# A change to a kernel

A Trainium2 kernel in raw Bass. Each change is traced through the code before it is run; then its result is given, and at the end why.

## The inputs

From the reference program:

~~~python
kernel_name = 'mk_perceiver_d1_seqx_r8_f3d151'
~~~

The reference program's inputs, by name, type and shape:

~~~text
x: float32 [32, 32, 256]
ctx_512: float32 [32, 257, 64]
L0_xattn_Wq: float32 [2048, 256]
L0_xattn_w_kc_q: float32 [16, 128, 192]
L0_xattn_w_kc_kv: float32 [16, 128, 64]
L0_xattn_W_qr: float32 [16, 192, 64]
L0_xattn_W_kr: float32 [16, 64, 64]
L0_xattn_Wo: float32 [256, 2048]
L0_attn_wq_codes: float32 [256, 2048]
L0_attn_wq_scales: float32 [8, 2048]
L0_attn_bq: float32 [2048]
L0_attn_wk_codes: float32 [256, 2048]
L0_attn_wk_scales: float32 [8, 2048]
L0_attn_bk: float32 [2048]
L0_attn_wv_codes: float32 [256, 2048]
L0_attn_wv_scales: float32 [8, 2048]
L0_attn_bv: float32 [2048]
L0_attn_wo_codes: float32 [2048, 256]
L0_attn_wo_scales: float32 [64, 256]
L0_attn_bo: float32 [256]
L0_ffn_router_weight: float32 [64, 256]
L0_ffn_gate_up_proj: float32 [64, 256, 192]
L0_ffn_down_proj: float32 [64, 96, 256]
~~~

## The kernel

This version passes the check below. Parts that the changes do not touch are left out, as marked.

~~~python
import concourse.bass as bass
from concourse import mybir
from contextlib import ExitStack
B, S, D = 32, 32, 256
NL, DC, DQ, R = 257, 64, 192, 64
H, HD = 16, 128
F = H * HD
E, I, TOPK, CAP = 64, 96, 8, 128
P = 128
T = B * S // P
BT = P // S
DCH = D // P
HP = H // 2
# ... lines 14 to 16 left out
GH = 4
GROUPS = H // GH
# ... lines 19 to 28 left out
SS = ["wo", "hT", "q0", "q1", "q2", "q3", "k0", "rT", "k1", "k2", "log", "k3", "sc", "v0", "pos", "v1", "v2", "v3",
      "pv0", "pv1", "pv2", "pv3"]
BEFORE = ("wo", "rT", "log", "pos")
BEHIND = {0: ["wo0"], 1: ["wo1"], 2: ["wo2"], 3: ["hT", "wo3"], 4: ["q0"], 5: ["q1"], 6: ["q2", "q3"], 7: ["k0", "rT"],
          8: ["k1", "k2", "log"], 9: ["k3"], 10: ["sc"], 11: ["v0", "pos"], 12: ["v1"], 13: ["v2"], 14: ["v3"],
          15: ["pv0"], 16: ["pv1"], 17: ["pv2"], 18: ["pv3"]}
# ... lines 35 to 46 stand in the diff
SLINKS = NLINKS + 4
RLINKS = NLINKS + 12
NB = 8
FREE = 1
def build(nc, x, ctx_in, Wq, kcq, kckv, Wqr, Wkr, Wo_x, codes, scales, bq, bk, bv, bo, rw, gup, dnp,
# ... lines 52 to 55 left out
    with ctx:
        def sb(name, shape, dt=f32):
            return ctx.enter_context(nc.sbuf_tensor(name, shape, dt))
        def sem(name):
            return ctx.enter_context(nc.semaphore(name))
        bank = [ctx.enter_context(nc.psum_tensor(f"bank{n}", [P, 512], f32)) for n in range(8)]
# ... lines 62 to 67 stand in the diff
        iota_e = sb("iota_e", [P, E])
        spare_i = sb("spare_i", [P, 1], mybir.dt.int32)
        slot0 = sb("slot0", [P, E])
        X = sb("X", [P, T, D])
        M = sb("M", [P, DCH, H * DC])
        N = sb("N", [P, HP, D])
        Wh = sb("Wh", [P, 8, 2048], f16)
        Wl = sb("Wl", [P, 8, 2048], f16)
        bqk = sb("bqk", [P, 2, H])
        bvT = sb("bvT", [P, H])
        bvh = sb("bvh", [P, H], f16)
        bvl = sb("bvl", [P, H], f16)
        obias = sb("obias", [P, D])
# ... lines 81 to 107 left out
        SPACE = 4 * 2048 + 2 * 256 + 2 * 512 + 2 * 512
        space = sb("space", [P, SPACE])
        at = [0]
        def cut(n, parts=P):
# ... lines 112 to 128 left out
        at[0] = 0
# ... lines 130 to 132 left out
        oTh, oTl = (cut(H * P // 2).bitcast(f16).rearrange("p (h t) -> p h t", h=H) for _ in range(2))
        h2h, h2l = (cut(DCH * P // 2).bitcast(f16).rearrange("p (c t) -> p c t", c=DCH) for _ in range(2))
        h3T = cut(DCH * P).rearrange("p (c t) -> p c t", c=DCH)
        sS = cut(H * S).rearrange("p (h t) -> p h t", h=H)
        sT = cut(H * S).rearrange("p (h t) -> p h t", h=H)
        oh = cut(TOPK * E).rearrange("p (k e) -> p k e", k=TOPK)
# ... lines 139 to 144 stand in the diff
        rs2 = sb("rs2", [P, 2])
        smax = sb("smax", [P, H])
        ssum = sb("ssum", [P, H])
        sinv = sb("sinv", [P, H])
# ... lines 149 to 157 left out
        count = sb("count", [P, E], bf16)
        sv = sb("sv", [P, E])
        sv2 = sb("sv2", [P, E])
        slotf = sb("slotf", [P, TOPK])
        slot = sb("slot", [P, TOPK], u32)
# ... lines 163 to 171 stand in the diff
        hh = Wf[0:I, 768:1024].rearrange("p (n t) -> p n t", n=2)
        ye = Wf[:, 1024:2048].rearrange("p (n d) -> p n d", n=4)
# ... lines 174 to 181 stand in the diff
        w_in = [sem(f"w_in{n}") for n in range(NPB)]
        ew_in = [sem(f"expert_weights_in{n}") for n in range(NB)]
        xe_in = [sem(f"expert_rows_in{n}") for n in range(NB)]
# ... lines 185 to 193 stand in the diff
            "f_Q", "f_Q_copied", "f_M", "f_M_copied"))
        xf = [sem("x_filled0"), sem("x_filled1")]
        xd = [sem("x_drained0"), sem("x_drained1")]
        x_high = sem("x_high")
        x_link, r_link, n_link, sT_ready, h1_ready, rope_link, roped, scored, maxed, expd, transposed, pt_ready, summed, last_ready, on_ready = (
            sem(n) for n in ("x_link", "r_link", "n_link", "sT_ready", "h1_ready", "rope_link", "roped", "scored", "maxed", "expd", "transposed",
                             "pt_ready", "summed", "last_ready", "on_ready"))
        sf = [sem("s_filled0"), sem("s_filled1")]
        sd = [sem("s_drained0"), sem("s_drained1")]
        s_high, s_link, h2_ready, shifted, s_expd, diag_ready, h3_ready, top_ready, e_ready, mask_ready, slot_ready = (
            sem(n) for n in ("s_high", "s_link", "h2_ready", "shifted", "s_expd", "diag_ready", "h3_ready", "top_ready",
                             "e_ready", "mask_ready", "slot_ready"))
        e_t, e_tc, e_gu, e_silu, e_h, e_dn, e_ye = (sem(n) for n in (
            "e_transposed", "e_xT_ready", "e_gate_up", "e_silu", "e_hidden", "e_down", "e_out_ready"))
        y_link, y_ready = sem("y_link"), sem("y_ready")
        passed = sem("passed")
# ... lines 210 to 212 left out
        XBANK = (bank[4], bank[5])
        SBANK = (bank[6], bank[7])
# ... lines 215 to 217 left out
        def spos(name, j, more=1):
            name = name[:2] if name[:2] == "wo" else name
            n = SS.index(name)
            if name in BEFORE:
                j = j + 1
            return n % 2, j * (len(SS) // 2) + n // 2 + more
        def high_count(name, i):
            return (i if name in XNEXT else i + 1) * len(XSPLIT) + XSPLIT.index(name) + 1
        def wait_pos(e, sems, pos):
            e.wait_ge(sems[pos[0]], pos[1] + (FREE if sems in (xd, sd) else 0))
        def part_of(w, u):
            return w[:, u // 2, 1024 * (u % 2):1024 * (u % 2) + 1024]
        def q_halves(name, parity, half, src):
            a = 4 * (name == "qb")
            dst = q2[parity][DC * half:DC * half + DC, :, a:a + 4, :].rearrange("p b c s -> p c b s")
            return dst, src[DC * parity:DC * parity + DC, :].rearrange("p (c b s) -> p c b s", c=4, b=BT)
        @block.sync
        def _(e):
            def load_fold_first(g):
                half = g % 2
                hs = slice(g * GH, g * GH + GH)
# ... lines 239 to 241 left out
                for c in range(2):
                    e.dma_start(fqr[half][:, :, c], Wqr[hs, c * QC:(c + 1) * QC, :].rearrange("h q r -> q h r")).then_inc(rope_in[half], 16)
                e.dma_start(fkr[half], Wkr[hs].rearrange("h d r -> d h r")).then_inc(rope_in[half], 16)
                if g >= 2:
                    e.wait_ge(f_b, g - 1)
                e.dma_start(fkq[half], kcq[hs].rearrange("h k q -> k h q")).then_inc(fold_in[half], 16)
                for c in range(DCH):
                    e.dma_start(fWo[half][:, c], Wo_x[c * P:(c + 1) * P, fs].rearrange("p (h k) -> p h k", h=GH)).then_inc(fold_in[half], 16)
            def load_fold_rest(g):
                half = g % 2
                hs = slice(g * GH, g * GH + GH)
                fs = slice(g * GH * HD, (g + 1) * GH * HD)
                if g >= 2:
                    e.wait_ge(f_m, g - 1)
                e.dma_start(fkv[half], kckv[hs].rearrange("h k d -> k h d")).then_inc(rest_in[half], 16)
                e.dma_start(fWq[half], Wq[fs, :].rearrange("(h k) d -> k h d", h=GH)).then_inc(rest_in[half], 16)
            def load_part(u):
# ... lines 259 to 281 stand in the diff
                    e.dma_start(C[:, :, c, :], ctx_in[bs, c * P:(c + 1) * P, :].rearrange("b p d -> p b d")).then_inc(ctx_ld, 16)
# ... lines 283 to 304 stand in the diff
                e.dma_start(gu[:, n], gup[bass.ds(ex, 1)].rearrange("o (c p) f -> p (o c) f", p=P)).then_inc(ew_in[n], 16)
                e.dma_start(dn[:, n], dnp[bass.ds(ex, 1)].rearrange("o i d -> i (o d)")).then_inc(ew_in[n], 16)
# ... lines 307 to 313 left out
            e.wait_ge(h3_free, T + FREE)
# ... lines 315 to 333 left out
        def _(e):
            links = [0]
            def link(ins):
                links[0] += 1
                ins.then_inc(pool_link, 1)
                e.wait_ge(pool_link, links[0])
            link(e.memset(ident[:, :], 0.0))
            e.affine_select(out=ident[:, :], in_=ident[:, :], compare_op=ALU.not_equal, fill=1.0, base=0,
                            pattern=[[-1, P]], channel_multiplier=1).then_inc(consts, 1)
            link(e.memset(ones16[:, :], 1.0))
            e.affine_select(out=before[:, :], in_=ones16[:, :], compare_op=ALU.is_gt, fill=0.0, base=0,
                            pattern=[[1, P]], channel_multiplier=-1).then_inc(consts, 1)
            link(e.iota(iota_i[:, :], pattern=[[1, E]], base=0, channel_multiplier=0))
            link(e.tensor_copy(iota_e[:, :], iota_i[:, :]))
            e.tensor_scalar(slot0[:, :], iota_e[:, :], float(CAP), float(-NOSLOT), ALU.mult, ALU.add).then_inc(iotas, 1)
            link(e.iota(spare_i[:, :], pattern=[[0, 1]], base=B * S, channel_multiplier=1))
            link(e.memset(h3[:, 0:D + E], 0.0))
            e.tensor_copy(h3[:, D + E:ROW], spare_i[:, :]).then_inc(iotas, 1)
            e.wait_ge(tab_in, 16 * 2)
            def rope_products(i):
                if not isinstance(i, int) or i > 0:
                    e.wait_ge(roped, i * (2 * BT))
                e.wait_ge(ctx_ld, i * 48 + 48)
                half = DC // 2
                e.tensor_tensor(Ct[:, :, :, 0:half], C[:, :, :, half:DC],
                                sinT[:, :, 0:half].unsqueeze(1).to_broadcast([P, BT, 3, half]), ALU.mult).then_inc(rope_link, 1)
                e.tensor_tensor(Ct[:, :, :, half:DC], C[:, :, :, 0:half],
                                sinT[:, :, half:DC].unsqueeze(1).to_broadcast([P, BT, 3, half]), ALU.mult).then_inc(rope_link, 1)
                e.wait_ge(rope_link, i * 3 + 2)
                e.tensor_tensor(C[:, :, :, :], C[:, :, :, :],
                                cosT[:, :, :].unsqueeze(1).to_broadcast([P, BT, 3, DC]), ALU.mult).then_inc(rope_link, 1)
            def rope_sums(i, b):
# ... lines 366 to 369 left out
                for d in range(2):
                    e.tensor_tensor(Cr[:, b, :, d, :], C[:, b], Ct[:, b], ALU.add).then_inc(roped, 1)
            def last_rows(i, b):
# ... lines 373 to 375 left out
                e.tensor_tensor(On[:, b % 2], Cr[:, b, 2, 0, :].unsqueeze(1).to_broadcast([P, RB, DC]),
                                pr[:, RB * (b % 2):RB * (b % 2) + RB, NL - 1:NL].to_broadcast([P, RB, DC]),
                                ALU.mult).then_inc(last_ready, 1)
# ... lines 379 to 388 left out
            for b in range(BT):
# ... lines 390 to 396 stand in the diff
                if not last:
                    rope_products(i + 1)
                for b in range(BT):
                    last_rows(i, b)
                    if isinstance(i, int) and i == 0:
                        for r, u in TILE_PARTS.items():
# ... lines 403 to 411 left out
            e.wait_ge(w_done, PARTS)
            e.memset(diag[:, :, :], 0.0).then_inc(zeroed, 1)
            tile(1, None)
            e.wait_ge(zero_out, 16 * (E // 8 + NY))
# ... lines 416 to 421 left out
            def add_out(j, first):
                for n in range(NB):
# ... lines 424 to 427 left out
                    e.indirect_dma_start(Y[n % NY][:, :], bass.IndirectOffsetOnAxis(ap=etok[:, n % 4:n % 4 + 1], axis=0), ye[:, n % 4], None,
                                         bounds_check=YROWS - 1, oob_is_err=False, compute_op=ALU.add).then_inc(ye_out[n % 4], 16)
            add_out(0, True)
            with e.Fori(1, E // NB) as j:
                add_out(j, False)
# ... lines 433 to 443 stand in the diff
                    e.copy(fkqT[:, 2 * p:2 * p + 2], bank[p][0:QC, :].rearrange("p (h c d) -> p h c d", h=2, c=2)).then_inc(f_ta, 1)
                for p in range(2):
                    e.copy(fWoT[:, 2 * p:2 * p + 2], bank[5 + p][:, :].rearrange("p (h d) -> p h d", h=2)).then_inc(f_ta, 1)
                e.wait_ge(f_n, g + 1)
# ... lines 448 to 459 stand in the diff
                                h3[:, :].unsqueeze(1).to_broadcast([P, 8, ROW])).then_inc(zero_out, 16)
                else:
                    e.dma_start(Y[n - E // 8].rearrange("(a p) d -> p a d", p=P),
                                h3[:, 0:D].unsqueeze(1).to_broadcast([P, YROWS // P, D])).then_inc(zero_out, 16)
            def x_use(name, i):
                bk_, need = xpos(name, i)
                src = XBANK[bk_]
                e.wait_ge(xf[bk_], need)
                if name == "hT":
                    dst, s = h1T[:, :, :], src[:, 0:D].rearrange("p (c t) -> p c t", c=DCH)
                elif name in ("qa", "qb"):
                    for n in range(2):
                        dst, s = q_halves(name, n, n, src)
# ... lines 473 to 475 left out
                elif name[:2] == "kt":
                    e.copy(KTh[:, int(name[2]) % 2, 0:NL], src[:, 0:NL]).then_inc(x_high, 1)
                    return
                else:
                    b = int(name[2])
                    dst, s = cT[:, :, S * b:S * b + S], src[:, 0:D].rearrange("p (c t) -> p c t", c=HP)
                e.copy(dst, s).then_inc(xd[bk_], 1)
# ... lines 483 to 498 left out
            def s_use(name, j):
                bk_, need = spos(name, j)
# ... lines 501 to 525 left out
            def tile(i, j, m, last=False):
# ... lines 527 to 531 left out
                for r in range(STEPS):
                    if i is not None:
# ... lines 534 to 544 left out
                        if isinstance(i, int) and i == 1:
                            if r == 0:
                                e.wait_ge(iotas, 2)
# ... lines 548 to 557 left out
            e.wait_ge(zeroed, 2)
# ... lines 559 to 564 left out
            def expert_copy(ex, n):
                e.wait_ge(e_t, ex + 1)
                e.copy(xeT[:, n % 2], bank[n % 2][:, 0:D].rearrange("p (c t) -> p c t", c=DCH)).then_inc(e_tc, 1)
            def experts(j, last):
                for n in range(NB):
# ... lines 570 to 572 left out
                    e.activation(sg[:, n % 2], bank[2 + n % 2][0:I, 0:P], ACT.Silu).then_inc(e_silu, 1)
            expert_copy(0, 0)
            with e.Fori(0, E // NB - 1) as j:
                experts(j, False)
            experts(E // NB - 1, True)
# ... lines 578 to 585 stand in the diff
                done[which] = done.get(which, 0) + 1
                s, n = LINKS[which]
                ins.then_inc(s, 1)
                e.wait_ge(s, base * n + done[which])
            def root_guess(var, y, t, which, base):
                link(e.tensor_scalar(var, var, 1e-5, None, ALU.add), which, base)
# ... lines 592 to 604 left out
            def all_stats(half):
                if half == 0:
                    e.wait_ge(x_in, 16)
# ... lines 608 to 612 left out
                else:
# ... lines 614 to 616 left out
                    root_guess(var, y, t, "n", 0)
                    for _ in range(NEWTON):
# ... lines 619 to 627 stand in the diff
                    e.tensor_copy(fqrT[:, 2 * p:2 * p + 2], bank[2 + p][0:R, 0:4 * QC].rearrange("p (h c d) -> p h c d", h=2, c=2)).then_inc(f_td, 1)
                e.tensor_copy(fkrT, bank[4][0:R, 0:GH * DC].rearrange("p (h d) -> p h d", h=GH)).then_inc(f_td, 1)
            rope_copies(0)
            for g in range(GROUPS):
                left = list(range(PART0[g], PART0[g + 1]))
                e.wait_ge(f_g, g + 1)
# ... lines 634 to 649 stand in the diff
                src = X[:, bass.ds(t, 1), :].rearrange("p o d -> p (o d)")
                alone(e)
# ... lines 652 to 657 left out
            def norm_apply(dst, t, which, base, mv, rs, ready):
                src = X[:, bass.ds(t, 1), :].rearrange("p o d -> p (o d)")
                root_steps(mv[:, 1:2], rs[:, 0:1], rs[:, 1:2], which, base, range(1, NEWTON))
                e.tensor_scalar(dst[:, 0:D], src, mv[:, 0:1], rs[:, 0:1], ALU.subtract, ALU.mult).then_inc(ready, 1)
            def x_low(name, i):
                bk_, need = xpos(name, i)
# ... lines 664 to 673 left out
            def max_row(i, r):
                e.wait_ge(scored, i * ROWS + r + 1)
                s = r % (2 * RB)
                e.tensor_reduce(nmax[:, s:s + 1], bank[r % 2][:, 0:NL], AX.X, ALU.max, negate=True).then_inc(maxed, 1)
            def normalise(i, b):
# ... lines 679 to 684 left out
                e.tensor_tensor(On[:, b % 2], On[:, b % 2], rinv[:, s:s + RB].unsqueeze(2).to_broadcast([P, RB, DC]),
                                ALU.mult).then_inc(on_ready, 1)
            def x_out(i):
                bk_, need = xpos("out", i)
# ... lines 689 to 700 left out
            def s_use(name, j):
                bk_, need = spos(name, j)
# ... lines 703 to 723 left out
                elif name == "log":
                    e.wait_ge(sf[bk_], need)
                    e.tensor_copy(lg[:, :], src[:, 0:E]).then_inc(sd[bk_], 1)
                    e.wait_ge(sd[bk_], need + FREE)
                    alone(e)
                    link(e.max(top[:, :], lg[:, :]), "r", j)
                    e.tensor_scalar(ntop[:, :], top[:, 0:1], -1.0, None, ALU.mult).then_inc(top_ready, 1)
                    link(e.max_index(topi[:, :], top[:, :], lg[:, :]), "r", j)
                elif name == "pos":
                    e.wait_ge(sf[bk_], need)
                    link(e.tensor_tensor(sv[:, :], src[:, 0:E], slot0[:, :], ALU.add), "r", j)
                    e.scalar_tensor_tensor(sv2[:, :], src[:, 0:E], float(CAP), sv[:, :], ALU.is_lt, ALU.mult).then_inc(sd[bk_], 1)
                    e.wait_ge(sd[bk_], need + FREE)
                    link(e.tensor_tensor(count[:, :], count[:, :], mask[:, :], ALU.add), "r", j)
            def chosen(j):
# ... lines 739 to 741 left out
                with nc.allow_low_precision(reason="zeros and ones"):
                    e.tensor_reduce(mask[:, :], oh.rearrange("p k e -> p e k"), AX.X, ALU.add).then_inc(mask_ready, 1)
# ... lines 744 to 749 left out
            def place(j):
                link(e.tensor_tensor(oh2, oh, sv2[:, :].unsqueeze(1).to_broadcast([P, TOPK, E]), ALU.mult), "r", j)
                link(e.tensor_reduce(slotf[:, :], oh2, AX.X, ALU.add), "r", j)
                e.tensor_scalar(slot[:, :], slotf[:, :], float(NOSLOT), None, ALU.add).then_inc(slot_ready, 1)
            def self_out(j):
                bk_, need = spos("wo", j)
                src = SBANK[bk_]
                e.wait_ge(sf[bk_], need)
                src2 = X[:, bass.ds(j, 1), :].rearrange("p o d -> p (o d)")
                e.scalar_tensor_tensor(src2, src[:, 0:D], 1.0 / WS, src2, ALU.mult, ALU.add).then_inc(sd[bk_], 1)
# ... lines 760 to 765 stand in the diff
            def next_h1(i):
                e.tensor_scalar(h1[:, :], X[:, bass.ds(i, 1), :].rearrange("p o d -> p (o d)"),
                                mv0[:, bass.ds(i, 1), 0:1].rearrange("p o d -> p (o d)"), rs0[:, 0, bass.ds(i, 1)],
                                ALU.subtract, ALU.mult).then_inc(h1_ready, 1)
            def tile(i, j, m, last=False):
# ... lines 771 to 776 left out
                for r in range(STEPS):
                    if i is not None:
# ... lines 779 to 782 left out
                        for name in X_AT.get(r, ()):
                            if name in XSPLIT and name not in XNEXT:
                                x_low(name, i)
                            elif name in XSPLIT and not last:
                                x_low(name, i + 1)
# ... lines 788 to 794 stand in the diff
                    if j is not None and r == 1:
# ... lines 796 to 801 stand in the diff
                        self_out_norm(m)
                    uses(BEHIND.get(r, ()))
                    if j is not None and r == 11:
                        softmax_sum(j)
                    if j is not None and r == 12:
                        softmax_end(j)
                    if m is not None and r == 9:
                        chosen(m)
                    if m is not None and r == 14:
                        weigh(m)
                    if m is not None and r == 15:
                        place(m)
                assert i is None or done["x"] == XLINKS, done
                assert j is None or done["s"] == SLINKS, done
# ... lines 816 to 822 stand in the diff
            next_h1(0)
# ... lines 824 to 832 stand in the diff
            e.wait_ge(zeroed, 3)
            with e.Fori(1, T - 2) as j:
                tile(j + 1, j, j - 1)
            tile(T - 1, T - 2, T - 3, last=True)
            tile(None, T - 1, T - 2)
            tile(None, None, T - 1)
            def experts(j, first):
                for n in range(NB):
                    e.wait_ge(e_silu, j * NB + n + 1)
                    e.tensor_tensor(hh[:, n % 2], sg[:, n % 2], bank[2 + n % 2][0:I, P:2 * P], ALU.mult).then_inc(e_h, 1)
# ... lines 843 to 848 left out
            def weighted(m, ex):
                e.tensor_copy(etok[:, m % 4:m % 4 + 1], xe[:, m, D + E:ROW])
                e.tensor_scalar(ye[:, m % 4], bank[4 + m % 2][:, 0:D], xe[:, m, bass.ds(ex + D, 1)], None, ALU.mult).then_inc(e_ye, 1)
# ... lines 852 to 866 left out
        def _(e):
            for s in (xd[0], xd[1], sd[0], sd[1]):
                e.sem_inc(s, FREE)
            e.wait_ge(consts, 2)
# ... lines 871 to 878 stand in the diff
                    e.wait_ge(f_td, 3 * g)
                for h in range(GH):
                    for c in range(2):
                        e.transpose(bank[2 + h // 2][0:R, (2 * (h % 2) + c) * QC:(2 * (h % 2) + c + 1) * QC], fqr[g % 2][:, h, c, :], ident[0:QC, 0:QC])
                    ins = e.transpose(bank[4][0:R, h * DC:(h + 1) * DC], fkr[g % 2][:, h, :], ident[0:DC, 0:DC])
                ins.then_inc(f_a, 1)
            def transposes(g):
                e.wait_ge(fold_in[g % 2], 48 * (g // 2) + 48)
# ... lines 887 to 892 stand in the diff
                        e.transpose(bank[p][0:QC, o + c * P:o + (c + 1) * P], fkq[g % 2][:, h, c * QC:(c + 1) * QC], ident[:, :])
                        ins = e.transpose(bank[5 + p][:, o + c * P:o + (c + 1) * P], fWo[g % 2][:, c, h, :], ident[:, :])
# ... lines 895 to 897 left out
            for g in range(GROUPS):
# ... lines 899 to 901 left out
                for h in range(GH):
                    for c in range(2):
                        ins = e.matmul(bank[7][0:QC, (2 * h + c) * DC:(2 * h + c + 1) * DC], fqrT[:, h, c, :], fkrT[:, h, :], start=True, stop=True)
# ... lines 905 to 912 stand in the diff
                ins.then_inc(f_q, 1)
                e.wait_ge(rest_in[g % 2], 32 * (g // 2) + 32)
                for h in range(GH):
# ... lines 916 to 921 stand in the diff
                        ins = e.matmul(bank[7][:, c * 256 + h * DC:c * 256 + (h + 1) * DC], fWq[g % 2][:, h, c * P:(c + 1) * P], fQ[:, h, :], start=True, stop=True)
                ins.then_inc(f_m, 1)
                if g < GROUPS - 1:
                    transposes(g + 1)
            e.wait_ge(f_md, GROUPS)
            e.wait_ge(f_na, GROUPS)
            def split(dst, terms, first=True, last=True):
                for n, (ah, al, bh, bl) in enumerate(terms):
                    e.matmul(dst, ah, bh, start=first and n == 0, stop=False)
                    e.matmul(dst, ah, bl, start=False, stop=False)
                    ins = e.matmul(dst, al, bh, start=False, stop=last and n == len(terms) - 1)
                return ins
            def x_use(name, i):
                bk_, need = xpos(name, i)
                dst = XBANK[bk_]
                e.wait_ge(xd[bk_], need - 1 + FREE)
# ... lines 938 to 988 left out
            def s_use(name, j):
                bk_, need = spos(name, j)
                dst = SBANK[bk_]
# ... lines 992 to 998 left out
                elif name[0] in "qk":
                    wait_pos(e, sd, spos("hT", j))
# ... lines 1001 to 1005 left out
                elif name == "sc":
                    wait_pos(e, sd, spos("k3", j))
# ... lines 1008 to 1015 left out
                elif name[:2] == "pv":
                    e.wait_ge(diag_ready, j * 4 + 4)
                    wait_pos(e, sd, spos("v3", j))
# ... lines 1019 to 1021 left out
                elif name[:2] == "wo":
                    if name == "wo0":
                        wait_pos(e, sd, spos("pv3", j))
                    a = 4 * int(name[2])
                    ins = split(dst[:, 0:D], [(oTh[:, h, :], oTl[:, h, :], Wh[:, 6 + h // 8, (h % 8) * D:(h % 8 + 1) * D],
                                               Wl[:, 6 + h // 8, (h % 8) * D:(h % 8 + 1) * D]) for h in range(a, a + 4)],
                                first=a == 0, last=a == 12)
                elif name == "log":
                    wait_pos(e, sd, spos("rT", j))
                    for k in range(DCH):
                        ins = e.matmul(dst[:, 0:E], h3T[:, k, :], rwT[:, k, :], start=k == 0, stop=k == DCH - 1)
                elif name == "pos":
                    e.wait_ge(mask_ready, j + 1)
                    e.matmul(dst[:, 0:E], before[:, :], mask[:, :], start=True, stop=False)
# ... lines 1036 to 1041 stand in the diff
                e.sem_inc(sf[bk_], 1)
                e.sem_inc(sd[bk_], 1)
            def x_skip(name, i):
                bk_, need = xpos(name, i)
                e.wait_ge(xd[bk_], need - 1 + FREE)
                e.sem_inc(xf[bk_], 1)
                e.sem_inc(xd[bk_], 1)
            def tile(i, j, m, last=False):
                def uses(names):
                    for name in names:
# ... lines 1052 to 1063 stand in the diff
                            sum_row(i, r - 3)
                        for name in X_AT.get(r, ()):
                            if name not in XNEXT:
                                x_use(name, i)
                            elif not last:
                                x_use(name, i + 1)
                            else:
                                x_skip(name, i + 1)
                    uses(BEHIND.get(r, ()))
# ... lines 1073 to 1085 stand in the diff
            tile(T - 1, T - 2, T - 3, last=True)
            tile(None, T - 1, T - 2)
# ... lines 1088 to 1101 left out
            def expert_down(j, n, before_that):
# ... lines 1103 to 1105 left out
                e.matmul(bank[4 + n % 2][:, 0:D], hh[:, n % 2], dn[:, n], start=True, stop=True).then_inc(e_dn, 1)
# ... lines 1107 to 1153 left out
~~~

## The check

Each version is built for the chip and then run in the instruction-level simulator with its race detector on. The run must end, and the outputs must be finite and agree with the reference within bounds. A version can fail by a data race, a semaphore race, a deadlock, NaN or inf, wrong values, a read of memory that it has not written, or a refusal by the build. The simulator fills memory that was never written with NaN and refuses most reads of bytes that still belong to an earlier tile.

## Change 1, to the kernel above

~~~diff
--- before.py
+++ after.py
@@ -35,12 +35,12 @@
 WS = 16.0
 STEPS = ROWS + 5
 PARTS = 16
-FOLD_PARTS = (0, 0, 2, 3)
+FOLD_PARTS = (1, 2, 2, 2)
 PART0 = [sum(FOLD_PARTS[:g]) for g in range(GROUPS + 1)]
-TILE_PARTS = dict(zip((0, 2, 3, 5, 6, 8, 9, 11, 12, 14, 15), range(PART0[GROUPS], PARTS)))
-NPB = 6
-BUFFER = [u % 3 for u in range(PART0[GROUPS])]
-BUFFER += [(PART0[GROUPS] % 3 + n) % NPB for n in range(PARTS - PART0[GROUPS])]
+TILE_PARTS = dict(zip((0, 2, 3, 5, 6, 8, 9, 11, 12), range(PART0[GROUPS], PARTS)))
+EARLY = 3
+NPB = EARLY + PARTS - PART0[GROUPS]
+BUFFER = [u % EARLY for u in range(PART0[GROUPS])] + list(range(EARLY, NPB))
 NEWTON = 3
 NLINKS = 6 + 2 * NEWTON
 XLINKS = 2 * BT
@@ -62,6 +62,7 @@
         XE = nc.dram_tensor("expert_rows", [E * CAP, ROW], f32, kind="Internal").ap()
         Y = [nc.dram_tensor(f"expert_sums{n}", [YROWS, D], f32, kind="Internal").ap() for n in range(NY)]
         ident = sb("ident", [P, P])
+        pick = sb("pick", [P, P])
         before = sb("before", [P, P], bf16)
         ones16 = sb("ones16", [P, P], bf16)
         iota_i = sb("iota_i", [P, E], mybir.dt.int32)
@@ -139,6 +140,7 @@
         oh2 = cut(TOPK * E).rearrange("p (k e) -> p k e", k=TOPK)
         diag = sb("diag", [P, H, P])
         h2 = sb("h2", [P, D])
+        brows = h2[0:3 * H, 0:P]
         h3 = sb("h3", [P, ROW])
         st2 = sb("st2", [P, 6])
         mv2 = sb("mv2", [P, 2])
@@ -163,9 +165,10 @@
         ring = sb("ring", [P, NB * (DCH * 2 * I + D)])
         gu = ring[:, 0:NB * DCH * 2 * I].rearrange("p (n c f) -> p n c f", n=NB, c=DCH)
         dn = ring[0:I, NB * DCH * 2 * I:].rearrange("p (n d) -> p n d", n=NB)
-        parts = [t.rearrange("p (n f) -> p n f", n=2) for t in (
-            ring[:, 0:2048], ring[:, 2048:4096],
-            diag[:, :, :].rearrange("p a b -> p (a b)"), space[:, 0:2048], space[:, 2048:4096], space[:, 4096:6144])]
+        scl = ring[:, 0:4096]
+        flat_diag = diag[:, :, :].rearrange("p a b -> p (a b)")
+        parts = [ring[:, 4096:5120], flat_diag[:, 0:1024], flat_diag[:, 1024:2048]]
+        parts += [space[:, 1024 * n:1024 * n + 1024] for n in range(NPB - EARLY)]
         Wf = Wh[:, :, :].rearrange("p u f -> p (u f)").bitcast(f32)
         xeT = Wf[:, 0:512].rearrange("p (n c t) -> p n c t", n=2, c=DCH)
         sg = Wf[0:I, 512:768].rearrange("p (n t) -> p n t", n=2)
@@ -174,8 +177,8 @@
         xe = Wf[:, 2048:2048 + NB * ROW].rearrange("p (n d) -> p n d", n=NB)
         ysum = Wl[:, :, :].rearrange("p u f -> p (u f)").bitcast(f32)[:, 0:NY * T * D].rearrange("p (y t d) -> p y t d", y=NY, t=T)
         etok = sb("etok", [P, 4], u32)
-        x_in, tab_in, rw_in, bias_in, ctx_ld, zero_out = (sem(n) for n in (
-            "x_in", "tables_in", "router_in", "biases_in", "context_in", "zero_out"))
+        x_in, tab_in, rw_in, bias_in, obias_in, ctx_ld, zero_out = (sem(n) for n in (
+            "x_in", "tables_in", "router_in", "biases_in", "obias_in", "context_in", "zero_out"))
         rope_in = [sem("fold_rope_in0"), sem("fold_rope_in1")]
         fold_in = [sem("fold_in0"), sem("fold_in1")]
         rest_in = [sem("fold_rest_in0"), sem("fold_rest_in1")]
@@ -185,9 +188,10 @@
         ye_out = [sem(f"expert_out{n}") for n in range(4)]
         sums_in = [sem(f"sums_in{n}") for n in range(T // FC)]
         scat, h3_free, stored = sem("scattered"), sem("h3_free"), sem("stored")
-        consts, iotas, zeroed, pool_link, rw_t, rwT_ready, ob_mm, ob_ready, w_done = (sem(n) for n in (
-            "consts", "iotas", "zeroed", "pool_link", "router_transposed", "rwT_ready", "obias_summed",
-            "obias_ready", "w_done"))
+        consts, iotas, zeroed, pool_link, rw_t, rwT_ready, w_done = (sem(n) for n in (
+            "consts", "iotas", "zeroed", "pool_link", "router_transposed", "rwT_ready", "w_done"))
+        pick_ready = sem("pick_ready")
+        scales_in, w_scaled = sem("scales_in"), sem("scales_spread")
         w_mul, w_high, bv_split = sem("w_dequantised"), sem("w_high"), sem("bv_split")
         f_a, f_b, f_ta, f_td, f_g, f_gd, f_n, f_na, f_q, f_qd, f_m, f_md = (sem(n) for n in (
             "f_rope_transposed", "f_transposed", "f_act_copied", "f_dve_copied", "f_G", "f_G_copied", "f_N", "f_N_copied",
@@ -259,23 +263,22 @@
                 n = BUFFER[u]
                 if n in BUFFER[:u]:
                     e.wait_ge(w_done, max(v for v in range(u) if BUFFER[v] == n) + 1)
-                elif n >= 3:
+                elif n >= EARLY:
                     e.wait_ge(f_m, GROUPS)
                 w, c, o = u // 4, u % 4 // 2, 1024 * (u % 2)
                 to, here = parts[n], w_in[n]
                 if w < 3:
-                    e.dma_start(to[:, 0], codes[w][c * P:(c + 1) * P, o:o + 1024]).then_inc(here, 16)
-                    for q in range(4):
-                        e.dma_start(to[32 * q:32 * q + 32, 1],
-                                    scales[w][4 * c + q:4 * c + q + 1, o:o + 1024].to_broadcast([32, 1024])).then_inc(here, 16)
+                    e.dma_start(to, codes[w][c * P:(c + 1) * P, o:o + 1024]).then_inc(here, 16)
                 else:
                     hs = slice(4 * (u % 4), 4 * (u % 4) + 4)
-                    e.dma_start(to[:, 0].rearrange("p (h d) -> p h d", h=4),
+                    e.dma_start(to.rearrange("p (h d) -> p h d", h=4),
                                 codes[w].rearrange("(h p) d -> p h d", p=P)[:, hs]).then_inc(here, 16)
-                    for q in range(4):
-                        e.dma_start(to[32 * q:32 * q + 32, 1].rearrange("p (h d) -> p h d", h=4),
-                                    scales[w].rearrange("(h q) d -> q h d", q=4)[q:q + 1, hs].to_broadcast([32, 4, D])
-                                    ).then_inc(here, 16)
+            def load_scales(w):
+                to = scl[32 * w:32 * w + 4, :]
+                if w < 3:
+                    e.dma_start(to.rearrange("q (c f) -> q c f", c=2), scales[w].rearrange("(c q) f -> q c f", q=4)).then_inc(scales_in, 16)
+                else:
+                    e.dma_start(to.rearrange("q (h d) -> q h d", h=H), scales[w].rearrange("(h q) d -> q h d", q=4)).then_inc(scales_in, 16)
             def load_context(i):
                 bs = bass.ds(i * BT, BT)
                 for c in range(2):
@@ -283,22 +286,26 @@
                 e.dma_start(C[:, :, 2, :], ctx_in[bs, 2 * P, :].unsqueeze(0).to_broadcast([P, BT, DC])).then_inc(ctx_ld, 16)
             load_fold_first(0)
             load_fold_rest(0)
+            for w in range(4):
+                load_scales(w)
+            load_part(0)
             load_context(0)
             load_fold_first(1)
             load_fold_rest(1)
+            load_part(1)
+            load_part(2)
             load_fold_first(2)
             e.dma_start(X[:, :, :], x.rearrange("(t p) d -> p t d", p=P)).then_inc(x_in, 16)
-            load_part(0)
+            load_part(3)
             load_fold_rest(2)
             load_fold_first(3)
-            load_part(1)
+            load_part(4)
             load_fold_rest(3)
-            load_part(2)
-            for u in range(3, 6):
-                load_part(u)
+            load_part(5)
+            load_part(6)
             e.wait_ge(roped, 2 * BT)
             load_context(1)
-            for u in range(6, PARTS):
+            for u in range(PART0[GROUPS], PARTS):
                 load_part(u)
             e.wait_ge(w_done, PARTS)
             def load_expert(ex, n):
@@ -390,7 +397,7 @@
                 rope_sums(0, b)
             def part_low(u):
                 e.wait_ge(w_high, u + 1)
-                e.tensor_tensor(part_of(Wl, u), parts[BUFFER[u]][:, 0], part_of(Wh, u), ALU.subtract).then_inc(w_done, 1)
+                e.tensor_tensor(part_of(Wl, u), parts[BUFFER[u]], part_of(Wh, u), ALU.subtract).then_inc(w_done, 1)
             for u in range(PART0[GROUPS]):
                 part_low(u)
             def tile(i, m, last=False):
@@ -433,11 +440,14 @@
         @block.scalar
         def _(e):
             e.dma_start(rwr, rw).then_inc(rw_in, 16)
+            for n, bias in enumerate((bq, bk, bv)):
+                e.dma_start(brows[H * n:H * n + H, :], bias.rearrange("(h p) -> h p", p=P)).then_inc(bias_in, 16)
+            e.dma_start(obias[:, :], bo.unsqueeze(0).to_broadcast([P, D])).then_inc(obias_in, 16)
             e.dma_start(cosT[:, :, :], rope_cos).then_inc(tab_in, 16)
             e.dma_start(sinT[:, :, :], rope_sin).then_inc(tab_in, 16)
             def part_high(u):
                 e.wait_ge(w_mul, u + 1)
-                e.copy(part_of(Wh, u), parts[BUFFER[u]][:, 0]).then_inc(w_high, 1)
+                e.copy(part_of(Wh, u), parts[BUFFER[u]]).then_inc(w_high, 1)
             for g in range(GROUPS):
                 e.wait_ge(f_b, g + 1)
                 for p in range(2):
@@ -448,12 +458,6 @@
                 e.copy(N[:, 2 * g:2 * g + 2, :], bank[5][:, :].rearrange("p (c d) -> p c d", c=2)).then_inc(f_na, 1)
                 for u in range(PART0[g], PART0[g + 1]):
                     part_high(u)
-                if g == 1:
-                    with nc.allow_non_contiguous_dma(reason="biases of 2048 elements"):
-                        for n, bias in enumerate((bq, bk)):
-                            e.dma_start(bqk[:, n, :], bias.rearrange("(h p) -> p h", p=P)).then_inc(bias_in, 16)
-                        e.dma_start(bvT[:, :], bv.rearrange("(h p) -> p h", p=P)).then_inc(bias_in, 16)
-                    e.dma_start(obias[:, :], bo.unsqueeze(0).to_broadcast([P, D])).then_inc(bias_in, 16)
             def blank(n):
                 if n < E // 8:
                     e.dma_start(XE.rearrange("(e c) d -> c e d", c=CAP)[:, 8 * n:8 * n + 8],
@@ -578,8 +582,15 @@
         @block.vector
         def _(e):
             e.memset(count[:, :], 0.0).then_inc(zeroed, 1)
+            e.wait_ge(consts, 1)
+            for w in range(4):
+                q = slice(32 * w, 32 * w + 4)
+                e.tensor_copy(pick[q, :].rearrange("p (q n) -> p q n", q=4),
+                              ident[q, q].unsqueeze(2).to_broadcast([4, 4, 32])).then_inc(pick_ready, 1)
             e.wait_ge(rw_t, 1)
             e.tensor_copy(rwT[:, :, :], bank[7][:, 0:DCH * E].rearrange("p (c n) -> p c n", c=DCH)).then_inc(rwT_ready, 1)
+            e.tensor_copy(bqk[:, :, :], bank[7][:, P:P + 2 * H].rearrange("p (n h) -> p n h", n=2)).then_inc(rwT_ready, 1)
+            e.tensor_copy(bvT[:, :], bank[7][:, P + 2 * H:P + 3 * H]).then_inc(rwT_ready, 1)
             done = {}
             LINKS = {"x": (x_link, XLINKS), "s": (s_link, SLINKS), "r": (r_link, RLINKS), "n": (n_link, 0)}
             def link(ins, which, base):
@@ -619,9 +630,12 @@
                         link(e.tensor_tensor(t, y, y, ALU.mult), "n", 0)
                         link(e.scalar_tensor_tensor(t, t, -0.5, var, ALU.mult, ALU.mult), "n", 0)
                         link(e.scalar_tensor_tensor(y, t, 1.5, y, ALU.add, ALU.mult), "n", 0)
-            def part_mul(u):
-                e.wait_ge(w_in[BUFFER[u]], 80 * BUFFER[:u + 1].count(BUFFER[u]))
-                e.scalar_tensor_tensor(parts[BUFFER[u]][:, 0], parts[BUFFER[u]][:, 0], WS, parts[BUFFER[u]][:, 1], ALU.mult, ALU.mult).then_inc(w_mul, 1)
+            def part_mul(u, lo, hi):
+                here = parts[BUFFER[u]]
+                e.wait_ge(w_in[BUFFER[u]], 16 * BUFFER[:u + 1].count(BUFFER[u]))
+                e.wait_ge(w_scaled, u + 1)
+                e.scalar_tensor_tensor(here[:, 0:512], here[:, 0:512], WS, lo[:, :], ALU.mult, ALU.mult)
+                e.scalar_tensor_tensor(here[:, 512:1024], here[:, 512:1024], WS, hi[:, :], ALU.mult, ALU.mult).then_inc(w_mul, 1)
             def rope_copies(g):
                 e.wait_ge(f_a, g + 1)
                 for p in range(2):
@@ -634,16 +648,14 @@
                 e.tensor_copy(fG, bank[7][0:QC, :].rearrange("p (h c d) -> p h c d", h=GH, c=2)).then_inc(f_gd, 1)
                 if g < GROUPS - 1:
                     rope_copies(g + 1)
-                if len(left) > 2:
-                    part_mul(left.pop(0))
+                if len(left) > 1:
+                    part_mul(left.pop(0), bank[1], bank[6])
                 e.wait_ge(f_q, g + 1)
                 e.tensor_copy(fQ, bank[0][:, 0:GH * DC].rearrange("p (h d) -> p h d", h=GH)).then_inc(f_qd, 1)
-                if len(left) > 1:
-                    part_mul(left.pop(0))
+                part_mul(left.pop(0), bank[1], bank[6])
                 e.wait_ge(f_m, g + 1)
                 e.tensor_copy(M[:, :, GH * DC * g:GH * DC * (g + 1)], bank[7][:, :].rearrange("p (c n) -> p c n", c=DCH)).then_inc(f_md, 1)
-                for u in left:
-                    part_mul(u)
+                assert not left
                 if g in (1, 2):
                     all_stats(g - 1)
             def norm_stats(t, which, base, st, mv):
@@ -760,6 +772,12 @@
                 e.wait_ge(sd[bk_], need + FREE)
                 link(e.tensor_tensor(src2, src2, obias[:, :], ALU.add), "r", j)
                 norm_stats(j, "r", j, st2, mv2)
+            def obias_out():
+                bk_, need = spos("wo", -1)
+                e.wait_ge(sf[bk_], need)
+                e.wait_ge(obias_in, 16)
+                e.scalar_tensor_tensor(obias[:, :], SBANK[bk_][:, 0:D], 1.0 / WS, obias[:, :], ALU.mult, ALU.add).then_inc(sd[bk_], 1)
+                e.wait_ge(sd[bk_], need + FREE)
             def self_out_norm(j):
                 e.wait_ge(h3_free, j + FREE)
                 norm_apply(h3, j, "r", j, mv2, rs2, h3_ready)
@@ -788,7 +806,7 @@
                         if r == 8 and not last:
                             next_h1(i + 1)
                         if isinstance(i, int) and i == 0 and r in TILE_PARTS:
-                            part_mul(TILE_PARTS[r])
+                            part_mul(TILE_PARTS[r], *SBANK)
                     if j is not None and r == 0:
                         x_out(j)
                         norm_root("s", j, mv1, rs1)
@@ -796,6 +814,8 @@
                         norm_apply(h2, j, "s", j, mv1, rs1, h2_ready)
                     if m is not None and r == 4:
                         self_out(m)
+                    if m is None and j == 0 and r == 4:
+                        obias_out()
                     if m is not None and r == 5:
                         norm_root("r", m, mv2, rs2)
                     if m is not None and r == 6:
@@ -816,7 +836,7 @@
                 assert m is None or done["r"] == RLINKS, done
             e.sem_inc(h3_free, FREE)
             e.wait_ge(iotas, 2)
-            e.wait_ge(bias_in, 64)
+            e.wait_ge(rwT_ready, 3)
             e.tensor_copy(bvh[:, :], bvT[:, :]).then_inc(bv_split, 1)
             e.wait_ge(bv_split, 1)
             e.tensor_tensor(bvl[:, :], bvT[:, :], bvh[:, :], ALU.subtract).then_inc(bv_split, 1)
@@ -824,9 +844,6 @@
             for name in ("qa", "qb", "kt0"):
                 x_low(name, 0)
             tile(0, None, None)
-            e.wait_ge(ob_mm, 1)
-            e.scalar_tensor_tensor(obias[:, :], bank[7][:, 0:D], 1.0 / WS, obias[:, :], ALU.mult, ALU.add).then_inc(ob_ready, 1)
-            e.wait_ge(ob_ready, 1)
             tile(1, 0, None)
             e.wait_ge(zero_out, 16 * (E // 8 + NY))
             e.tensor_scalar(h3[:, D + E:ROW], h3[:, D + E:ROW], float(-(B * S + P)), None, ALU.add).then_inc(zeroed, 1)
@@ -871,8 +888,19 @@
             e.wait_ge(rw_in, 16)
             for c in range(DCH):
                 ins = e.transpose(bank[7][:, c * E:(c + 1) * E], rwr[:, c * P:(c + 1) * P], ident[0:E, 0:E])
-            ins.then_inc(rw_t, 1)
-            e.wait_ge(rwT_ready, 1)
+            e.wait_ge(bias_in, 48)
+            e.transpose(bank[7][:, P:P + 3 * H], brows, ident[0:3 * H, 0:3 * H]).then_inc(rw_t, 1)
+            e.wait_ge(rwT_ready, 3)
+            def spread_scales(u, lo, hi):
+                if u:
+                    e.wait_ge(w_mul, u)
+                else:
+                    e.wait_ge(pick_ready, 4)
+                    e.wait_ge(scales_in, 64)
+                q = slice(32 * (u // 4), 32 * (u // 4) + 4)
+                o = 1024 * (u % 4)
+                e.matmul(lo[:, :], pick[q, :], scl[q, o:o + 512], start=True, stop=True)
+                e.matmul(hi[:, :], pick[q, :], scl[q, o + 512:o + 1024], start=True, stop=True).then_inc(w_scaled, 1)
             def rope_transposes(g):
                 e.wait_ge(rope_in[g % 2], 48 * (g // 2) + 48)
                 if g:
@@ -887,6 +915,7 @@
                 if g:
                     e.wait_ge(f_qd, g)
                     e.wait_ge(f_na, g)
+                    e.wait_ge(w_mul, PART0[g])
                 for h in range(GH):
                     p, o = h // 2, 256 * (h % 2)
                     for c in range(2):
@@ -905,8 +934,11 @@
                 ins.then_inc(f_g, 1)
                 if g < GROUPS - 1:
                     rope_transposes(g + 1)
+                left = list(range(PART0[g], PART0[g + 1]))
                 e.wait_ge(f_gd, g + 1)
                 e.wait_ge(f_ta, g * 4 + 4)
+                if len(left) > 1:
+                    spread_scales(left.pop(0), bank[1], bank[6])
                 for h in range(GH):
                     for c in range(2):
                         ins = e.matmul(bank[0][:, h * DC:(h + 1) * DC], fkqT[:, h, c, :], fG[:, h, c, :], start=c == 0, stop=c == 1)
@@ -916,6 +948,8 @@
                     q = DC * (h % 2)
                     ins = e.matmul(bank[5][q:q + DC, (h // 2) * D:(h // 2 + 1) * D], fkv[g % 2][:, h, :], fWoT[:, h, :], start=True, stop=True)
                 ins.then_inc(f_n, 1)
+                spread_scales(left.pop(0), bank[1], bank[6])
+                assert not left
                 e.wait_ge(f_qd, g + 1)
                 for h in range(GH):
                     for c in range(DCH):
@@ -1036,6 +1070,20 @@
                     ins = e.matmul(dst[:, 0:E], ones16[:, :], count[:, :], start=False, stop=True)
                 if name not in ("wo0", "wo1", "wo2"):
                     ins.then_inc(sf[bk_], 1)
+            def obias_sum(name):
+                bk_, need = spos("wo", -1)
+                dst = SBANK[bk_]
+                if name == "wo0":
+                    e.wait_ge(sd[bk_], need - 1 + FREE)
+                    e.wait_ge(w_done, PARTS)
+                    e.wait_ge(bv_split, 2)
+                a = 4 * int(name[2])
+                ins = split(dst[:, 0:D], [(bvh[:, h:h + 1].to_broadcast([P, P]), bvl[:, h:h + 1].to_broadcast([P, P]),
+                                           Wh[:, 6 + h // 8, (h % 8) * D:(h % 8 + 1) * D],
+                                           Wl[:, 6 + h // 8, (h % 8) * D:(h % 8 + 1) * D]) for h in range(a, a + 4)],
+                            first=a == 0, last=a == 12)
+                if name == "wo3":
+                    ins.then_inc(sf[bk_], 1)
             def skip(name, j):
                 bk_, need = spos(name, j)
                 e.wait_ge(sd[bk_], need - 1 + FREE)
@@ -1052,12 +1100,16 @@
                         t = m if name[:2] == "wo" or name in BEFORE else j
                         if t is not None:
                             s_use(name, t)
+                        elif name[:2] == "wo" and j == 0:
+                            obias_sum(name)
                         elif name not in ("wo0", "wo1", "wo2") and (j is not None or m is not None):
                             skip(name, m + 1 if j is None else j - 1)
                 for r in range(STEPS):
                     if i is not None:
                         if r < ROWS:
                             score_row(i, r)
+                        if isinstance(i, int) and i == 0 and r in TILE_PARTS:
+                            spread_scales(TILE_PARTS[r], *SBANK)
                         if 2 <= r <= ROWS + 1:
                             transpose_row(i, r - 2)
                         if 3 <= r <= ROWS + 2:
@@ -1073,13 +1125,6 @@
             for name in XS:
                 (x_use(name, 0) if name in XNEXT else x_skip(name, -1))
             tile(0, None, None)
-            e.wait_ge(w_done, PARTS)
-            e.wait_ge(bv_split, 2)
-            ins = split(bank[7][:, 0:D], [(bvh[:, h:h + 1].to_broadcast([P, P]), bvl[:, h:h + 1].to_broadcast([P, P]),
-                                           Wh[:, 6 + h // 8, (h % 8) * D:(h % 8 + 1) * D],
-                                           Wl[:, 6 + h // 8, (h % 8) * D:(h % 8 + 1) * D]) for h in range(H)])
-            ins.then_inc(ob_mm, 1)
-            e.wait_ge(ob_ready, 1)
             tile(1, 0, None)
             with e.Fori(1, T - 2) as j:
                 tile(j + 1, j, j - 1)
~~~

### Trace

1. The diff in order.
   - FOLD_PARTS becomes (1,2,2,2), with nine TILE_PARTS. EARLY is 3 and NPB is 12.
   - New SBUF tile `pick`. `brows` is a view of h2.
   - `scl` is ring columns 0:4096. `parts` become 1024 columns wide, in ring, diag and space.
   - New semaphores obias_in, pick_ready, scales_in and w_scaled. ob_mm and ob_ready go.
   - Sync: one DMA per part, four load_scales, and a new order.
   - Pool and scalar: views narrow. Biases load at the start as rows.
   - Vector: builds pick, copies biases from bank 7, part_mul reads PSUM, and obias_out is added.
   - PE: bias transpose, spread_scales into banks 1/6 or 6/7, a w_mul wait in `transposes`, and obias_sum in place of the block before tile 1.

2. Constants. PART0 = [0,1,3,5,7] and TILE_PARTS maps r = 0,2,3,5,6,8,9,11,12 to parts 7..15. NPB = 3+16-7 = 12. BUFFER = 0,1,2,0,1,2,0 then 3..11. `parts` has 3+9 = 12 entries. The space slices end at 9216, below SPACE = 8192+512+1024+1024 = 10752. ring has 8*(384+256) = 5120 columns, so scl takes 0:4096 and parts[0] takes 4096:5120, disjoint. diag has 16*128 = 2048 columns for two parts. All sizes fit.

3. Are the scales spread to the right rows? pick[32w+a, 32q+n] = ident[32w+a, 32w+q], a 4x4 identity repeated 32 times, so output row m receives scl row m//32. For w<3, column c*2048 + 1024*(u%2) equals 1024*(u%4), which is `o`. For w=3, heads 4*(u%4) start at 1024*(u%4). The old code placed scale row 4c+q on partitions 32q..32q+31, and "(c q) f -> q c f" gives the same; "(h q) d" also agrees. Values match, up to an fp32 multiplication by one and zeros.

4. Is the matmul legal? K is 4, with both operands at partition 0, 32, 64 or 96. The Trainium skill's TensorE page gives row tile starts 0/32/64/96. Output is 512 fp32, one bank. Could two row tiles meet in one bank? Parts 3 and 4 change row tile, but part 4 waits `w_mul` 4, after part 3 has been spread and read. part_mul has one SBUF tensor and one PSUM tensor, within the single-PSUM-input rule. The build's own view of base partition 96 is not printed.

5. Banks 1 and 6 in the fold. Both take transposes, and scalar copies them out with four f_ta increments per group. PE waits `f_ta, g * 4 + 4` before the first spread. The later spread waits w_mul u. The next group's transposes wait `w_mul, PART0[g]`: 1, 3, 5. The last group has no next transposes: does tile 0 overwrite bank 1 while part 6 is still being read? Vector runs part_mul(6) before the M copy that increments f_md, and PE waits `f_md, GROUPS`. VectorE is strict FIFO, so that read is finished. Banks 0, 5 and 7, written meanwhile, are other banks.

6. part_mul issues two instructions with one increment on the second. Scalar waits w_mul and reads all 1024 columns; the first half precedes on the same FIFO engine. Neither half reads the other's output.

7. Deadlock in the fold.
   - Group 0: part 0 is loaded early and its spread waits pick_ready 4 and scales_in 64. Four vector copies and four DMAs supply them. Vector's copies wait consts 1, the ident increment, the first on Pool. PE's spread follows f_n, and vector reaches part_mul after rope_copies(1), whose inputs load_fold_first(1) has issued.
   - Scalar part_high(0), then Pool part_low(0) after rope_sums (context 0 is already issued), gives w_done 1, which releases load_part(3). Then load_fold_rest(2) needs only f_m 1.
   - load_part(4) needs w_done 2 and comes after load_fold_first(3), whose visible wait is f_b 2. Group 1 has parts 1 and 2 and its fold data already issued.
   - load_part(5) needs w_done 3, part 2 in group 1. load_part(6) needs w_done 4, part 3 in group 2, whose data and part 4 have been issued.
   
   No cycle. w_in waits are 16, 32 and 48 on buffer 0, each load held behind w_done of the previous use.

8. Late parts 7..15 each have a buffer and wait f_m 4. The newly covered space columns 6144:9216 held fold data cut in lines left out; fold matmul operands are consumed by f_m 4. Is some later-stage tile there written too early? The second layout is 3 hidden lines, then oTh, oTl, h2h, h2l, h3T and sS. All but h3T are self-attention data. PE's hT comes at r=3 of tile(1,0), behind obias_sum("wo0") at r=0, which waits `w_done, PARTS`. So the first fills follow the last Pool read. The moved wait still covers Wh and Wl.

9. Tile 0: bank 6/7 spreads. PE at r=3 waits w_mul 9, which vector issues at its r=2 after row work. The scores and x uses of PE r=2 are already issued, and vector's printed work at r does not require PE r+1; some vector lines are left out. The Pool and scalar placement of parts is left out too; the new rows are all among the old rows.

10. Bank 6 protocol. spos("wo",-1) = (0, 0*11+0+1) = need 1. PE waits sd >= 0+1, supplied by the FREE increment. wo0..wo3 accumulate with start only at a=0, and wo3 increments sf to 1. Does skip also run for wo3? The elif comes first, so it does not. Vector at r=4 waits sf 1, updates obias after obias_in 16, makes sd 2 and waits for 2. q0 needs sd >= 2-1+1 = 2, which is exactly that. Tile 0 has j None, so neither branch fires; in the loop m is not None. hT on bank 7 between wo2 and wo3 cannot clear bank 6's bits. Vector's reads of banks 6/7 for part 15 finished before w_done 16.

11. Biases. Transposing brows [48,128] puts bias n, head h at bank 7 column 128+16n+h. DCH*E = 128, so no overlap with the router. The copies take 128:160 as [2,16] and 160:176. bias_in reaches 48 from three DMAs, matching PE. rwT_ready counts three and both waits say 3. Vector first overwrites h2 in tile(1,0), long after it waited rw_t. The old bias_in 64 wait is replaced on vector; whether an unprinted line waits for it is not visible.

12. Ring reuse: load_expert follows `w_done, PARTS` on sync. w_done 16 implies w_mul 16, hence every scl read is done. Pool clears diag behind the same wait.

13. Space and semaphores: pick adds 512 bytes per partition. The net gain is eight semaphores (six w_in, four new names, two removed). The full totals cannot be formed from the printed lines.

14. Weighing: no fault follows from the printed lines. The riskiest new access is space 6144:9216 as part buffers together with the w_done wait moved into tile 1, closed by `e.wait_ge(w_done, PARTS)` in obias_sum("wo0") ahead of hT. What remains open is the build's acceptance of a 4-row matmul at partition 96, and the hidden step placement. The forecast is a pass.

Verdict before the run: it passes the check (chance of passing: 80 in 100).

### Result

The version passed the check. It also gave the right result on a Trainium2 chip.

## Why change 1 passed

A near version failed with a data race:

~~~text
RaceCondition: Serialization hazard (Pool instruction with Q7 core 0 writing SBUF partitions 32-47 then Pool instruction with Q7 core 2 writing SBUF partitions 32-47): the earlier instruction is Pool instruction #9 and engine Pool is only synchronized with Pool instructions through #7 when the current instruction issues; two Q7 cores both reading, or both writing, the same 16 SBUF partitions at the same time can corrupt data and hang the Pool engine (seen on trn2 hardware). Make the Pool engine wait for the earlier instruction's completion before it issues the current one.
Earlier instruction:
[cut]
~~~

From that version to this one:

~~~diff
--- before.py
+++ after.py
@@ -348,9 +348,4 @@
             e.affine_select(out=ident[:, :], in_=ident[:, :], compare_op=ALU.not_equal, fill=1.0, base=0,
                             pattern=[[-1, P]], channel_multiplier=1).then_inc(consts, 1)
-            e.wait_ge(consts, 1)
-            for w in range(4):
-                q = slice(32 * w, 32 * w + 4)
-                e.tensor_copy(pick[q, :].rearrange("p (q n) -> p q n", q=4),
-                              ident[q, q].unsqueeze(2).to_broadcast([4, 4, 32])).then_inc(pick_ready, 1)
             link(e.memset(ones16[:, :], 1.0))
             e.affine_select(out=before[:, :], in_=ones16[:, :], compare_op=ALU.is_gt, fill=0.0, base=0,
@@ -588,4 +583,9 @@
         def _(e):
             e.memset(count[:, :], 0.0).then_inc(zeroed, 1)
+            e.wait_ge(consts, 1)
+            for w in range(4):
+                q = slice(32 * w, 32 * w + 4)
+                e.tensor_copy(pick[q, :].rearrange("p (q n) -> p q n", q=4),
+                              ident[q, q].unsqueeze(2).to_broadcast([4, 4, 32])).then_inc(pick_ready, 1)
             e.wait_ge(rw_t, 1)
             e.tensor_copy(rwT[:, :, :], bank[7][:, 0:DCH * E].rearrange("p (c n) -> p c n", c=DCH)).then_inc(rwT_ready, 1)
@@ -892,9 +892,10 @@
             e.transpose(bank[7][:, P:P + 3 * H], brows, ident[0:3 * H, 0:3 * H]).then_inc(rw_t, 1)
             e.wait_ge(rwT_ready, 3)
-            e.wait_ge(pick_ready, 4)
-            e.wait_ge(scales_in, 64)
             def spread_scales(u, lo, hi):
                 if u:
                     e.wait_ge(w_mul, u)
+                else:
+                    e.wait_ge(pick_ready, 4)
+                    e.wait_ge(scales_in, 64)
                 q = slice(32 * (u // 4), 32 * (u // 4) + 4)
                 o = 1024 * (u % 4)
~~~

The easiest place to break is the build of `pick` from `ident`. Its four copies start at partitions 0, 32, 64 and 96 and cover four partitions each. They now run on VectorE behind `e.wait_ge(consts, 1)`, which covers the `affine_select` that finishes `ident`. PE reads `pick` only after `e.wait_ge(pick_ready, 4)`.

The near version issued those copies on Pool. Each incremented `pick_ready`, but Pool never waited for it before `link(e.memset(ones16[:, :], 1.0))`. By the settled rule, Q7 cores are counted from the operand's start partition. A copy starting at 32 therefore has core 0 write partitions 32-47, while a Pool instruction starting at 0 has core 2 write them. That is the message's pair. It is likely the `w = 1` copy against that memset, since the message does not name the operands. The two write different tensors; sharing the 16 partitions is enough, by the message.

Moving the copies to VectorE leaves the Pool instructions printed around that place starting at partition 0, so each core keeps its own partitions. The `link` waits also order each memset before its `affine_select`. The third difference only moves PE's waits into the `u == 0` branch and does not touch Pool's order.

The trace in hindsight. The forecast was right. Recounted against the code: `PART0` is [0,1,3,5,7], `NPB` 12, `SPACE` 10752, the semaphore gain 8, and `q0` waits for sd 2. Step 7 names the ordering that matters for `pick`: "Vector's copies wait consts 1, the ident increment". It treats this as deadlock freedom and never asks which engine may safely write at starts 32, 64 and 96. Steps 5, 8 and 10 closed the bank, space and obias risks. The pass settles for the build the doubt in steps 4 and 14 about a 4-row matmul at partition 96, and the chip result agrees with it. Steps 8, 9, 11 and 13 leaned partly on left-out lines.

To carry over. When small setup copies at nonzero start partitions are added, check their engine: on Pool, a neighbour with another start partition can put two Q7 cores on the same 16 partitions, even for different tensors, unless Pool waits for the earlier one's completion.
